# A change to a kernel

A Trainium2 kernel in Tile for eight cores. Each change is traced through the code before it is run; then its result is given, and at the end why.

## The inputs

From the reference program:

~~~python
kernel_name = 'mk_conv_preact_d2_conv_nhwc768_00b6f5'
~~~

The reference program's inputs, by name, type and shape, before any split over the cores:

~~~text
x: bfloat16 [4, 32, 32, 768]
L0_conv_Wq: bfloat16 [768, 768]
L0_conv_bq: bfloat16 [768]
L0_conv_Wk: bfloat16 [768, 768]
L0_conv_bk: bfloat16 [768]
L0_conv_Wv: bfloat16 [768, 768]
L0_conv_bv: bfloat16 [768]
L0_conv_Wp: bfloat16 [768, 768]
L0_conv_bp: bfloat16 [768]
L0_conv_rel_h: bfloat16 [63, 64]
L0_conv_rel_w: bfloat16 [63, 64]
L1_conv_w_qkv: bfloat16 [2304, 768]
L1_conv_b_qkv: bfloat16 [2304]
L1_conv_w_pool_q: bfloat16 [3, 3, 1, 64]
L1_conv_w_pool_k: bfloat16 [3, 3, 1, 64]
L1_conv_w_pool_v: bfloat16 [3, 3, 1, 64]
L1_conv_g_q: bfloat16 [64]
L1_conv_b_q: bfloat16 [64]
L1_conv_g_k: bfloat16 [64]
L1_conv_b_k: bfloat16 [64]
L1_conv_g_v: bfloat16 [64]
L1_conv_b_v: bfloat16 [64]
L1_conv_rel_pos_h: bfloat16 [127, 64]
L1_conv_rel_pos_w: bfloat16 [127, 64]
L1_conv_w_proj: bfloat16 [768, 768]
L1_conv_b_proj: bfloat16 [768]
~~~

## The kernel

This version passes the check below. Parts that the changes do not touch are left out, as marked.

~~~python
import numpy as np
import ml_dtypes
import concourse.tile as tile
from concourse import bass, mybir
from concourse.libnrt import (
    PhysicalAddress,
    TRN2_NUM_CORES_PER_NODE,
    get_dma_mask_from_physical,
    logical_to_physical_core_id,
)
from concourse.kernels.custom_comms.operand import DstId, remote_transfer
BF = mybir.dt.bfloat16
F32 = mybir.dt.float32
ACT = mybir.ActivationFunctionType
ALU = mybir.AluOpType
AX = mybir.AxisListType
POOL = mybir.EngineType.Pool
SP = mybir.EngineType.SP
NODE = TRN2_NUM_CORES_PER_NODE
C = 768
NCT = 6
TOK = 1024
NPAIR = 3
EPS = 1e-5
SAFE = (1e-20, 1e20)
CHUNKS = ([(0, 512), (512, 256), (768, 128), (896, 128)], [(0, 384), (384, 256), (640, 128), (768, 128), (896, 128)])
BANKS = {"s": 3, "o": 2, "cv": 3}
PIECES = [[3, 3], [3, 3], [3, 3], [4, 2]]
def input_shard_spec():
    b = ("core_a", "core_b")
    return {
        "x": (b, None, None, None),
        "L0_conv_Wq": (None, "hbm"),
        "L0_conv_Wk": (None, "hbm"),
        "L0_conv_Wv": (None, "hbm"),
        "L0_conv_bq": ("hbm",),
        "L0_conv_bk": ("hbm",),
        "L0_conv_bv": ("hbm",),
        "L0_conv_Wp": ("hbm", None),
        "L1_conv_w_proj": ("hbm", None),
        "L1_conv_b_proj": ("hbm",),
    }
def _constants():
    bf = ml_dtypes.bfloat16
    ident = np.eye(128, dtype=np.float32).astype(bf)
    anti = np.zeros((128, 64), np.float32)
    for j in range(63):
        anti[j, 62 - j] = 1.0
    t = np.arange(TOK)
    oh = np.zeros((64, TOK), np.float32)
    oh[t // 32, t] = 1.0
    oh[32 + t % 32, t] = 1.0
    g = np.arange(384) // 24
    gm = (g[:, None] == g[None, :]).astype(np.float32)
    gm = np.ascontiguousarray(gm.reshape(3, 128, 3, 128).transpose(1, 0, 2, 3))
    cen = np.tile(np.eye(64, dtype=np.float32) - 1.0 / 64.0, (2, 1))
    return ident, anti.astype(bf), oh.astype(bf), gm.astype(bf), cen.astype(np.float32)
def _peer(arm, rank):
    log = arm.logical
    pd = logical_to_physical_core_id(log - log % 8 + rank, 0, trn_type="TRN2")
    pa = PhysicalAddress.from_phys(pd)
    return DstId(rid=pa.rid, pnc=pa.pnc), get_dma_mask_from_physical(arm.pa.phys, pd)
def _arrivals(arm):
    phys = [logical_to_physical_core_id(arm.logical + r, 0, trn_type="TRN2") for r in range(8)]
    return sum(bin(get_dma_mask_from_physical(p, phys[0])).count("1") for p in phys)
def kernel(tc, ins, outs):
    nc = tc.nc
    out = outs[0]
    pid = nc.partition_id()
    unsafe = _pass(tc, ins, out, pid % 2, False)
    with tc.If(unsafe > 0):
        _pass(tc, ins, out, pid % 2, True)
def _pass(tc, ins, out, hf, true_max):
    nc = tc.nc
    mm = nc.tensor.matmul
    act = nc.scalar.activation
    vec = nc.vector
    tg = "t" if true_max else "f"
    ident_np, anti_np, oh_np, gm_np, cen_np = _constants()
    with (
        tc.sbuf_pool(name="const", bufs=1) as cp,
        tc.sbuf_pool(name="work", bufs=1) as wp,
        tc.sbuf_pool(name="rot", bufs=2) as rp,
        tc.psum_pool(name="ps", bufs=1) as psp,
    ):
        def bank(tag, shape, dt=F32, name=None):
            return psp.tile(shape, dt, name=name or tag, tag=tag, bufs=BANKS[tag])
        nc.scalar.preload_act_table_set("natural_log_exp_and_others")
        epst = cp.tile([128, 1], F32, name="epst")
        vec.memset(epst[:], EPS)
        xv = ins["x"][:].rearrange("b h w c -> (b h w) c").rearrange("(t p) c -> p t c", p=128)
        xtok = wp.tile([128, 8, C], BF, name="xtok", tag="xn")
        ident = cp.tile([128, 128], BF, name="ident")
        nc.sync.dma_start(out=ident[:], in_=nc.inline_tensor(ident_np, name=tg + "c_ident")[:])
        for i in range(4):
            nc.sync.dma_start(out=xtok[:, 2 * i:2 * i + 2, :], in_=xv[:, 2 * i:2 * i + 2, :])
        gm = cp.tile([128, 3, 3, 128], BF, name="gm")
        nc.sync.dma_start(out=gm[:], in_=nc.inline_tensor(gm_np, name=tg + "c_gm")[:])
        ones = cp.tile([128, 1], BF, name="ones")
        vec.memset(ones[:], 1.0)
        w0 = {}
        for k in ("q", "k", "v"):
            w0[k] = wp.tile([128, NCT, 384], BF, name="w0" + k, tag="w0" + k)
        def load0(k):
            nc.sync.dma_start(out=w0[k][:], in_=ins["L0_conv_W" + k][:].rearrange("(t p) n -> p t n", p=128))
        def small(name, eng, src, cols, pat, **kw):
            raw = cp.tile([128, cols], BF, name=name)
            eng.dma_start(out=raw[:], in_=src.rearrange(pat, **kw))
            return raw
        anti = cp.tile([128, 64], BF, name="anti")
        nc.sync.dma_start(out=anti[:], in_=nc.inline_tensor(anti_np, name=tg + "c_anti")[:])
        def rel_raw(name, eng, src):
            r = cp.tile([63, 2, 64], BF, name=name)
            for j in range(2):
                eng.dma_start(out=r[:, j, :], in_=src[0:63, :])
            return r
        rels = {"h0": rel_raw("relh0", nc.sync, ins["L0_conv_rel_h"][:]), "w0": rel_raw("relw0", nc.sync, ins["L0_conv_rel_w"][:])}
        load0("q")
        bq0 = small("bq0", nc.sync, ins["L0_conv_bq"][:], 3, "(t p) -> p t", p=128)
        bk0 = small("bk0", nc.sync, ins["L0_conv_bk"][:], 3, "(t p) -> p t", p=128)
        load0("k")
        QA = wp.tile([128, 6, TOK], BF, name="QA")
        KA = wp.tile([128, 6, TOK], BF, name="KA")
        oh = nc.inline_tensor(oh_np, name=tg + "c_oh")
        for h in range(2):
            sl = slice(64, 128) if h % 2 == 0 else slice(0, 64)
            nc.sync.dma_start(out=KA[sl, h::2, :], in_=oh[:].unsqueeze(1).to_broadcast([64, 3, TOK]))
        load0("v")
        bv0 = small("bv0", nc.sync, ins["L0_conv_bv"][:], 3, "(t p) -> p t", p=128)
        bp0 = small("bp0", nc.sync, ins["L0_conv_bp"][:], 6, "(t p) -> p t", p=128)
        wp0 = wp.tile([128, NPAIR, C], BF, name="wp0")
        nc.sync.dma_start(out=wp0[:], in_=ins["L0_conv_Wp"][:].rearrange("(t p) n -> p t n", p=128))
        wq1r = wp.tile([128, 3, 3, C], BF, name="wq1r", tag="A")
        for t in range(3):
            nc.sync.dma_start(
                out=wq1r[:, t],
                in_=ins["L1_conv_w_qkv"][bass.ds(hf * 384 + t * 768, 384), :].rearrange("(a p) c -> p a c", p=128),
            )
        wp1r = wp.tile([128, 3, 2, 384], BF, name="wp1r", tag="B")
        for j, off in enumerate((hf * 384, 384 - hf * 384)):
            nc.sync.dma_start(
                out=wp1r[:, :, j, :],
                in_=ins["L1_conv_w_proj"][:, bass.ds(off, 384)].rearrange("(a p) c -> p a c", p=128),
            )
        rels["h1"] = rel_raw("relh1", nc.gpsimd, ins["L1_conv_rel_pos_h"][:])
        rels["w1"] = rel_raw("relw1", nc.gpsimd, ins["L1_conv_rel_pos_w"][:])
        bp1 = small("bp1", nc.gpsimd, ins["L1_conv_b_proj"][:], 3, "(t p) -> p t", p=128)
        b1 = []
        for t, nm in enumerate("qkv"):
            raw = cp.tile([128, 6], BF, name="b1" + nm)
            for j in range(2):
                nc.gpsimd.dma_start(out=raw[64 * j:64 * j + 64, :],
                                  in_=ins["L1_conv_b_qkv"][bass.ds(hf * 384 + t * 768, 384)].rearrange("(a p) -> p a", p=64))
            b1.append(raw)
        def vec64(name):
            raw = cp.tile([128, 1], BF, name=name)
            for j in range(2):
                nc.gpsimd.dma_start(out=raw[64 * j:64 * j + 64, :], in_=ins[name][:].rearrange("(p o) -> p o", o=1))
            return raw
        gq, gk, gv = (vec64("L1_conv_g_" + k) for k in "qkv")
        lbq, lbk, lbv = (vec64("L1_conv_b_" + k) for k in "qkv")
        cen = cp.tile([128, 64], F32, name="cen")
        nc.gpsimd.dma_start(out=cen[:], in_=nc.inline_tensor(cen_np, name=tg + "c_cen")[:])
        D = cp.tile([128, 3, 3, 128], BF, name="D")
        DS = cp.tile([128, 3, 2, 2, 64], BF, name="DS")
        nc.gpsimd.memset(DS[:], 0.0)
        lo, hi = slice(0, 64), slice(64, 128)
        wcs = []
        for t, k in enumerate("qkv"):
            raw = cp.tile([128, 9], BF, name="wc" + k)
            for j in range(2):
                nc.gpsimd.dma_start(
                    out=raw[64 * j:64 * j + 64, :],
                    in_=ins["L1_conv_w_pool_" + k][:].rearrange("a b o c -> c (a b o)"),
                )
            wcs.append(raw)
        tabs = {}
        for k in ("h0", "w0", "h1", "w1"):
            tabs[k] = cp.tile([128, 160], BF, name="tab" + k)
            vec.memset(tabs[k][:], 0.0)
        V0 = wp.tile([128, 8, 6, 65], BF, name="V0")
        nc.gpsimd.memset(V0[:, :, :, 64:65], 1.0)
        gqf, gkf = (cp.tile([128, 1], F32, name=n) for n in ("gqf", "gkf"))
        def conv_weights():
            nc.gpsimd.tensor_copy(gqf[:], gq[:])
            nc.gpsimd.tensor_copy(gkf[:], gk[:])
            for t in range(3):
                f = wcs[t]
                for dy in range(3):
                    for src, dst, dx in ((lo, lo, 1), (hi, lo, 2), (lo, hi, 0), (hi, hi, 1)):
                        nc.gpsimd.tensor_scalar_mul(D[src, t, dy, dst], cen[src, :], f[src, 3 * dy + dx:3 * dy + dx + 1])
                    for cd, dx in ((0, 2), (1, 0)):
                        src = hi if dy == 1 else lo
                        nc.gpsimd.tensor_scalar_mul(DS[src, t, cd, dy // 2, :], cen[src, :], f[src, 3 * dy + dx:3 * dy + dx + 1])
        flip = [0]
        def evac_bias(o, i, b):
            flip[0] ^= 1
            if flip[0]:
                vec.tensor_scalar(o, i, b, None, ALU.add)
            else:
                act(o, i, ACT.Identity, bias=b, scale=1.0)
        def evac(o, i, on_act=None):
            flip[0] ^= 1
            if flip[0] if on_act is None else not on_act:
                vec.tensor_copy(o, i)
            else:
                act(o, i, ACT.Copy)
        def build_table(name, raw, base):
            tab = tabs[name]
            ps = bank("cv", [128, 64], F32, "tps")
            behind(mm(ps[:, 0:63], raw[:].rearrange("p a d -> p (a d)"), anti[0:63, 0:63], start=True, stop=True), anchor[0])
            act(tab[0:64, base + 64:base + 127], ps[0:64, 0:63], ACT.Copy, scale=8.0)
            act(tab[64:128, base:base + 63], ps[64:128, 0:63], ACT.Copy, scale=8.0)
            return tab
        def relative(QP, th, tw):
            RH = rp.tile([128, NPAIR, TOK], BF, name="RH", tag="P", bufs=3)
            RW = rp.tile([128, NPAIR, TOK], BF, name="RW", tag="P", bufs=3)
            QV = QP[:].rearrange("p h (a b) -> p h a b", b=32)
            for g0 in range(0, 32, 5):
                n = min(5, 32 - g0)
                ph = bank("s", [128, 5, NPAIR, 32], F32, "relh")
                for i in range(n):
# ... lines 223 to 226 left out
                for i in range(n):
                    s = 31 - (g0 + i)
                    mm(pw[:, i], tw[:, s:s + 128], QV[:, :, :, g0 + i], start=True, stop=True)
                evac(RW[:].rearrange("p h (a b) -> p b h a", b=32)[:, g0:g0 + n], pw[:, 0:n])
            nc.sync.dma_start(out=QA[64:96, 0::2, :], in_=RH[64:96])
            nc.sync.dma_start(out=QA[96:128, 0::2, :], in_=RW[96:128])
            nc.sync.dma_start(out=QA[0:32, 1::2, :], in_=RH[0:32])
            nc.sync.dma_start(out=QA[32:64, 1::2, :], in_=RW[32:64])
        def split_pair(eng, dst, src, p, sl):
            eng.tensor_copy(dst[0:64, 2 * p, sl], src[0:64])
            eng.tensor_copy(dst[64:128, 2 * p + 1, sl], src[64:128])
        def inv_sqrt(v):
            act(v, v, ACT.Ln, bias=epst[:], scale=1.0)
            return act(v, v, ACT.Exp, scale=-0.5)
        anchor = [None]
        def gn_coeffs(sums, n):
            sp = rp.tile([128, 2, 3, 2, 2], BF, name="gsp", tag="gsp")
            vec.tensor_copy(sp[:, 0], sums)
            vec.tensor_tensor(sp[:, 1], sums, sp[:, 0], ALU.subtract)
            ps = bank("cv", [128, 3, 2, 2], F32, "gps")
            for s in range(3):
                ts = [(t, k) for t in range(3) if abs(t - s) <= 1 for k in range(2)]
                for i, (t, k) in enumerate(ts):
                    m = mm(ps[:, s], gm[:, t, s, :], sp[:, k, t], start=i == 0, stop=i == len(ts) - 1)
            ps = ps[:].rearrange("p s a v -> p (s a) v")
            anchor[0] = m
            ng = rp.tile([128, NCT], F32, name="ng", tag="ng")
            vec.tensor_scalar(ng[:], ps[:, :, 0], -1.0 / n, None, ALU.mult)
            sq = rp.tile([128, NCT], F32, name="gsq", tag="gsq")
            vec.tensor_tensor(sq[:], ng[:], ng[:], ALU.mult)
            r = rp.tile([128, NCT], F32, name="gr", tag="gr")
            vec.scalar_tensor_tensor(r[:], ps[:, :, 1], 1.0 / n, sq[:], ALU.mult, ALU.subtract)
            vec.tensor_scalar(r[:], r[:], 0.0, None, ALU.max)
            inv_sqrt(r[:])
            return r, ng
        def normalise(dst, src, r, ng, sl):
            nmr = rp.tile([128, NCT], F32, name="gnmr", tag="gnmr")
            for ct in range(NCT):
                if ct == 1:
                    vec.tensor_tensor(nmr[:], ng[:], r[:], ALU.mult)
                k = ct % 3 * 2 + ct // 3
                if ct % 3 == 2:
                    act(dst[:, ct, sl], src[:, ct, sl], ACT.Identity, bias=nmr[:, k:k + 1], scale=r[:, k:k + 1])
                else:
                    vec.tensor_scalar(dst[:, ct, sl], src[:, ct, sl], ng[:, k:k + 1], r[:, k:k + 1], ALU.add, ALU.mult)
        turned = [None]
        rall = cp.tile([128, 2, 6, 8], F32, name="rall")
        def attention(L, V, fill, finish, keys):
            OT = wp.tile([128, NPAIR * TOK], BF, name=f"OT{L}", tag="OT")
            order = [(c, h) for c in range(len(CHUNKS[L])) for h in range(6)]
            P = {}
            O = {}
            def scores(i):
                c, h = order[i]
                t0, n = CHUNKS[L][c]
                P[i] = rp.tile([128, 8, n], BF, name="P", tag="P", bufs=3)
# ... lines 283 to 285 left out
                def block(k0):
                    s = bank("s", [128, per, n], F32, "S")
                    for j in range(per):
                        mm(s[:, j], keys(h, k0 + j), QA[:, h, t0:t0 + n], start=True, stop=True)
                    act(P[i][:, k0:k0 + per, :], s[:], ACT.Exp, scale=0.125)
                return [lambda k0=k0: block(k0) for k0 in range(0, 8, per)]
            def shifted_scores(p, h, t0, n):
                for q0 in range(0, n, 128):
# ... lines 294 to 296 left out
                    m = rp.tile([128, 2], F32, name="m", tag="m")
# ... lines 298 to 301 left out
                    e = rp.tile([128, 8, 128], BF, name="e", tag="kp")
# ... lines 303 to 308 left out
            def values(i):
# ... lines 310 to 312 left out
                if h % 2 == 0:
                    O[c, h // 2] = rp.tile([128, nq, 2, 64], BF, name="O", tag="O", bufs=2)
                o = O[c, h // 2]
                box = []
                def av(qt):
                    if not box:
                        box.append(bank("o", [128, nq, 65], F32, "po"))
                    for kt in range(8):
                        mm(box[0][:, qt], P[i][:, kt, qt * 128:(qt + 1) * 128], V[:, kt, h, :], start=kt == 0, stop=kt == 7)
                def norm():
                    po = box[0]
                    r = rall[:, L, h, t0 // 128:t0 // 128 + nq]
                    vec.reciprocal(r, po[:, :, 64])
                    vec.tensor_tensor(o[:, :, h % 2, :], po[:, :, 0:64], r.unsqueeze(2).to_broadcast([128, nq, 64]), ALU.mult)
                def last():
                    av(nq - 1)
                    norm()
                return [lambda qt=qt: av(qt) for qt in range(nq - 1)] + [last]
            def turn(i):
                c, h = order[i]
                t0, n = CHUNKS[L][c]
                o, p = O[c, h // 2], h // 2
                pt = bank("o" if L == 1 and c == 0 else "cv", [128, n], BF, "pt")
                for qt in range(n // 128):
                    nc.tensor.transpose(pt[:, qt * 128:(qt + 1) * 128], o[:, qt].rearrange("p a d -> p (a d)"), ident[:])
                dst = OT[:, NPAIR * t0 + p * n:NPAIR * t0 + (p + 1) * n]
                if L == 0:
                    turned[0] = vec.tensor_scalar(dst, pt[:], bv0[:, p:p + 1], None, ALU.add)
                else:
                    turned[0] = vec.scalar_tensor_tensor(dst, pt[:], gv[:], QR[:, p, t0:t0 + n], ALU.mult, ALU.add)
            queue = {}
            def merge(i, first, blocks):
                for f in first:
                    f()
# ... lines 347 to 356 left out
            def after(i):
                c, h = order[i]
                s = i + 1 if h == 5 else i + 2
                if h % 2 == 1:
                    queue.setdefault(s, []).append(lambda: turn(i))
                if h == 5:
                    for d, fs in finish(OT, c).items():
                        queue.setdefault(s + d, []).extend(fs)
# ... lines 365 to 394 left out
        def behind(later, earlier):
            tc.add_manual_dep(later.ins, earlier.ins.name,
                              mybir.DependencyInfo(mybir.DependencyClass.NoSync, mybir.DependencyReason.DATA), reason="order")
        def warm(src, n, cols, anchor=None):
            w = bank("cv", [128, 512], F32, "warm")
            for _ in range(n):
                m = mm(w[:, 0:cols], src[:, 0:128], src[:, 0:cols], start=True, stop=True)
                if anchor is not None:
                    behind(m, anchor)
                anchor = m
        xT = wp.tile([128, NCT, TOK], BF, name="xT")
        wsrc = cp.tile([128, 512], BF, name="wsrc")
        vec.memset(wsrc[:], 0.0)
        warm(wsrc, 5, 512)
        def turn_x(tt, anchor=None):
            pt = bank("s", [128, NCT, 128], BF, "xt")
            for ct in range(NCT):
                t = nc.tensor.transpose(pt[:, ct], xtok[:, tt, ct * 128:(ct + 1) * 128], ident[:])
                if anchor is not None:
                    behind(t, anchor)
            evac(xT[:, :, tt * 128:(tt + 1) * 128], pt[:], on_act=True)
        gsum = bank("cv", [128, 3, 2, 2, 8], F32, "gsum")
        for g in range(4):
            xs = rp.tile([128, 2, C], BF, name="xs", tag="P", bufs=3)
            for j in range(2):
                tt = 2 * g + j
                vec.tensor_tensor(xs[:, j], xtok[:, tt], xtok[:, tt], ALU.mult)
                if g < 3:
                    turn_x(tt)
                for k, src in enumerate((xtok[:, tt], xs[:, j])):
                    for ct in range(NCT):
                        m = mm(gsum[:, ct % 3, ct // 3, k, tt:tt + 1], src[:, ct * 128:(ct + 1) * 128], ones[:], start=True, stop=True)
        sums = rp.tile([128, 3, 2, 2], F32, name="sums", tag="sums")
        vec.tensor_reduce(sums[:], gsum[:], AX.X, ALU.add)
        for tt in (6, 7):
            turn_x(tt, m)
        g0 = gn_coeffs(sums[:], 24.0 * TOK)
        xn = wp.tile([128, NCT, TOK], BF, name="xn0", tag="xn")
        for c in range(2):
            normalise(xn, xT, *g0, slice(c * 512, (c + 1) * 512))
            if c == 0:
                th0 = build_table("h0", rels["h0"], 0)
                tw0 = build_table("w0", rels["w0"], 32)
                warm(wsrc, 3, 512, anchor[0])
        def project(tag, w, cols, x, c):
            ps = bank(tag, [128, 512], F32, "pj0")
            for ct in range(NCT):
                mm(ps[:], w[:, ct, cols], x[:, ct, c * 512:(c + 1) * 512], start=ct == 0, stop=ct == NCT - 1)
            return ps
        QP0 = wp.tile([128, NPAIR, TOK], BF, name="QP0", tag="QP")
        for c in range(2):
# ... lines 446 to 450 left out
        def key0(p, c):
            sl = slice(c * 512, (c + 1) * 512)
            ps = project("cv", w0["k"], slice(p * 128, (p + 1) * 128), xn, c)
            kp = rp.tile([128, 512], BF, name="kp", tag="kp")
            evac_bias(kp[:], ps[:], bk0[:, p:p + 1])
            split_pair(vec, KA, kp[:], p, sl)
        def val0(tt):
            ps = bank("cv", [128, 384], F32, "pv")
            for ct in range(NCT):
                mm(ps[:], xn[:, ct, tt * 128:(tt + 1) * 128], w0["v"][:, ct, :], start=ct == 0, stop=ct == NCT - 1)
            vec.tensor_copy(V0[:, tt, :, 0:64], ps[:].rearrange("p (h d) -> p h d", d=64))
        relative(QP0, th0, tw0)
# ... lines 463 to 466 left out
        def bias_x():
            for ct in range(NCT):
                vec.tensor_scalar(xT[:, ct], xT[:, ct], bp0[:, ct:ct + 1], None, ALU.add)
        wq1T = wp.tile([128, NCT, 1152], BF, name="wq1T")
        wp1T = wp.tile([128, NCT, 384], BF, name="wp1T")
        def tr_wq(t, ct2, on_act, anchor):
            pt = bank("cv", [128, 2, 384], BF, "wt")
            for j in range(2):
                for a in range(3):
                    m = nc.tensor.transpose(pt[:, j, a * 128:(a + 1) * 128], wq1r[:, t, a, (ct2 + j) * 128:(ct2 + j + 1) * 128], ident[:])
                    if anchor is not None:
                        behind(m, anchor)
            evac(wq1T[:, ct2:ct2 + 2, t * 384:(t + 1) * 384], pt[:], on_act=on_act)
        def tr_wp(ct2, on_act):
            pt = bank("cv", [128, 2, 384], BF, "wt2")
            for j in range(2):
                ct = ct2 + j
                for a in range(3):
                    nc.tensor.transpose(pt[:, j, a * 128:(a + 1) * 128],
                                        wp1r[:, a, ct // 3, (ct % 3) * 128:(ct % 3 + 1) * 128], ident[:])
            evac(wp1T[:, ct2:ct2 + 2, :], pt[:], on_act=on_act)
        def wq_steps(t, on_act=False, anchor=None):
            return [lambda ct2=ct2: tr_wq(t, ct2, on_act, anchor) for ct2 in range(0, NCT, 2)]
        tab1 = []
        def tables1():
            tab1.extend((build_table("h1", rels["h1"], 0), build_table("w1", rels["w1"], 32)))
        fill0 = {
            0: [lambda tt=tt: val0(tt) for tt in range(4, 8)],
            1: [lambda c=c: key0(1, c) for c in range(2)],
            2: [lambda c=c: key0(2, c) for c in range(2)],
            3: [conv_weights, bias_x],
            7: wq_steps(0),
            8: [lambda ct2=ct2: tr_wp(ct2, False) for ct2 in range(0, NCT, 2)],
            9: [tables1],
        }
        RCV = wp.tile([128, NCT * TOK], BF, name="RCV")
        RO = wp.tile([128, NPAIR * TOK], BF, name="RO")
        LAST = len(CHUNKS[1]) - 1
        G = [nc.dram_tensor(f"{tg}gather{j}", [8, 128, 384], BF)[:] for j in range(7)]
        GS = wp.tile([128, 8, 384], BF, name="GS")
        G.append(GS[:].rearrange("p r n -> r p n"))
        ok = wp.tile([128, 1], F32, name="ok")
        oks = wp.tile([128, 8, 1], F32, name="oks")
        acc = xT
        st1 = cp.tile([128, NCT, len(CHUNKS[0]), 6], F32, name="st1")
        with tc.collective(
            replica_groups=[list(range(8))],
            shared_outs=[RCV[:], RO[:], GS[:], oks[:]] + G[:7],
            sems=sum(len(p) for p in PIECES) + len(CHUNKS[1]) + 8 + 1,
        ) as cc:
            sem = iter(cc.sems)
            def send(s, mk):
                for arm in tc.SwitchCoreId([POOL], n=NODE):
                    to, src, dst = mk(arm.logical % 8)
                    did, mask = _peer(arm, to)
                    cc.remote_dma_fused([
                        remote_transfer(dst_ids=[did], dma_engine_mask=mask, remote_sem=s.sem, src=src, dst=dst)
                    ])
            lastpp = [None]
            def finish0(OT, c):
                t0, n = CHUNKS[0][c]
                sl = slice(t0, t0 + n)
                early, late = [], []
                ct0 = 0
                for k in PIECES[c]:
                    snd = rp.tile([128, k, n], BF, name="snd", tag="snd", bufs=2) if c < len(CHUNKS[0]) - 1 else wp.tile([128, k, n], BF, name=f"snd{ct0}")
                    dst = RCV[:, NCT * t0 + ct0 * n:NCT * t0 + (ct0 + k) * n]
                    s = next(sem)
                    a = acc[:, ct0:ct0 + k, sl]
                    def part(j, snd=snd, ct0=ct0):
                        ps = bank("cv", [128, n], F32, "pp")
                        for p in range(NPAIR):
                            o = NPAIR * t0 + p * n
                            lastpp[0] = mm(ps[:], wp0[:, p, (ct0 + j) * 128:(ct0 + j + 1) * 128], OT[:, o:o + n], start=p == 0, stop=p == NPAIR - 1)
                        evac(snd[:, j], ps[:], on_act=True if c == len(CHUNKS[0]) - 1 else None)
                    def go(snd=snd, dst=dst, s=s, a=a):
                        send(s, lambda r: (r ^ 1, snd[:].rearrange("p k n -> p (k n)"), dst))
                        (nc.gpsimd if c >= 2 else vec).tensor_tensor(a, a, snd[:], ALU.add)
                    def recv(k=k, dst=dst, s=s, a=a):
                        cc.wait_inc(s, 16, acquire=[dst])
                        vec.tensor_tensor(a, a, dst.rearrange("p (k n) -> p k n", k=k), ALU.add)
                    def stats(ct):
                        vec.bn_stats(st1[:, ct, c], acc[:, ct, sl])
                    early += [lambda j=j, f=part: f(j) for j in range(k)] + [go]
                    late += [recv] + [lambda ct=ct0 + j, f=stats: f(ct) for j in range(k)]
                    ct0 += k
                plan = {0: early}
                for i, f in enumerate(late):
                    plan.setdefault(3 + (i + 1) // 2, []).append(f)
                return plan
            attention(0, V0, fill0, finish0, lambda h, kt: KA[:, h, kt * 128:(kt + 1) * 128])
            mv = rp.tile([128, 3, 2, 2], F32, name="mv", tag="mv")
            for t in range(NCT):
                vec.bn_aggr(mv[:, t % 3, t // 3], st1[:, t])
            sq1 = rp.tile([128, 3, 2], F32, name="sq1", tag="sq1")
            vec.tensor_tensor(sq1[:], mv[:, :, :, 0], mv[:, :, :, 0], ALU.mult)
            vec.tensor_tensor(mv[:, :, :, 1], mv[:, :, :, 1], sq1[:], ALU.add)
            for f in wq_steps(1, True, lastpp[0]) + wq_steps(2, True, lastpp[0]):
                f()
            g1 = gn_coeffs(mv[:], 24.0)
            xn1 = wp.tile([128, NCT, TOK], BF, name="xn1", tag="xn")
            warm(wsrc, 4, 512, anchor[0])
            normalise(xn1, acc, *g1, slice(0, TOK))
            QP1 = wp.tile([128, NPAIR, TOK], BF, name="QP1", tag="QP")
            QR = wp.tile([128, NPAIR, TOK], BF, name="QR", tag="A")
            pads = []
            for tag in ("xa", "w0k", "w0v", "w0q"):
                x = wp.tile([128, 3, 34, 16], BF, name="pad" + tag, tag=tag)
                nc.gpsimd.memset(x[:], 0.0)
                pads.append([x[:, j] for j in range(3)])
            units = [(0, h) for h in range(6)]
            for p in range(NPAIR):
                units += [(1, 2 * p), (1, 2 * p + 1), (2, 2 * p), (2, 2 * p + 1)]
            cvs, yys = {}, {}
# ... lines 581 to 595 left out
            def unit_conv(u):
# ... lines 597 to 607 left out
                sq = rp.tile([128, 8, 64], BF, name="sq", tag="sq")
                y = pc[:].rearrange("p a (f d) -> p (a f) d", d=64)
                act(sq[:], y, ACT.Square, scale=0.125)
                rs = rp.tile([128, 8], F32, name="rs", tag="rs")
                vec.tensor_reduce(rs[:], sq[:], AX.X, ALU.add)
                cvs[u] = y, rs
            def unit_scale(u):
                t, h = units[u]
                y, rs = cvs.pop(u)
                scaled[0] = inv_sqrt(rs[:])
                rb = rs[:].unsqueeze(2).to_broadcast([128, 8, 64])
                if t == 2:
                    scaled[1] = vec.tensor_tensor(V0[:, :, h, 0:64], y, rb, ALU.mult)
                    return
                if h % 2 == 0:
                    yys[t, h // 2] = rp.tile([128, 8, 2, 64], BF, name="yy", tag="yy")
                scaled[1] = vec.tensor_tensor(yys[t, h // 2][:, :, h % 2, :], y, rb, ALU.mult)
# ... lines 625 to 634 left out
                def tok(ap):
                    return ap.rearrange("p (b m f) -> p b m f", b=4, f=2)
# ... lines 637 to 663 left out
            xr = wp.tile([128, 3, TOK], BF, name="xr", tag="B")
            def residual():
                for q in range(3):
                    qr = vec.tensor_scalar(QR[:, q], QP1[:, q], lbv[:], None, ALU.add)
                    r = vec.tensor_scalar(xr[:, q], acc[:, bass.ds(hf * 3 + q, 1), :].squeeze(1), bp1[:, q:q + 1], None, ALU.add)
                    behind(r, qr)
            fill1 = {i: pair_steps(10 + 2 * i, "cv") for i in range(5)}
            fill1[0].append(residual)
            ov = out[:].rearrange("b h w c -> b (h w) c")
            bad = cp.tile([1, 1], mybir.dt.int32, name="bad")
            def finish1(OT, c):
# ... lines 675 to 679 left out
                fin = rp.tile([128, nt, 384], BF, name="fin", tag="snd", bufs=2)
                def swap():
                    send(s1, lambda r: (r ^ 1, OT[:, blk], RO[:, blk]))
                def arrive():
                    cc.wait_inc(s1, 16, acquire=[RO[:, blk]])
                def part(j):
                    ps = bank("cv", [128, 384], F32, "fo")
# ... lines 687 to 703 left out
                def store(j):
                    ts = t0 + j * 128
                    for arm in tc.SwitchCoreId([POOL, SP], n=NODE):
                        if arm.logical % 8 == 0:
                            cc.wait_inc(s2[j], _arrivals(arm), acquire=[GS[:] if c == LAST else G[ts // 128]])
                            for b in range(4):
                                if c in (LAST - 1, LAST - 2):
                                    for h in range(2):
                                        nc.sync.dma_start(out=ov[b, ts:ts + 128, h * 384:(h + 1) * 384], in_=G[ts // 128][2 * b + h])
                                    continue
                                src = GS[:, 2 * b:2 * b + 2, :] if c == LAST else G[ts // 128][2 * b:2 * b + 2].rearrange("h p n -> p h n")
                                dst = ov[b, ts:ts + 128, :].rearrange("p (h n) -> p h n", h=2)
                                nc.sync.dma_start(out=dst, in_=src)
                def check():
                    rr = rall[:].rearrange("p a b c -> p (a b c)")
                    inr = [rp.tile([128, 96], F32, name=f"inr{j}") for j in range(2)]
                    behind(vec.tensor_scalar(inr[0][:], rr, SAFE[0], None, ALU.is_gt), turned[0])
                    behind(vec.tensor_scalar(inr[1][:], rr, SAFE[1], None, ALU.is_lt), turned[0])
                    vec.tensor_tensor(inr[0][:], inr[0][:], inr[1][:], ALU.mult)
                    vec.tensor_reduce(ok[:], inr[0][:], AX.X, ALU.min)
                    s = next(sem)
                    cc.remote_dma_broadcast_einops(oks[:], ok[:], remote_sem=s, repeat="R p f -> S p R f")
                    def judge():
                        cc.wait_inc(s, 16, acquire=[oks[:]])
                        okb = rp.tile([128, 2], BF, name="okb")
                        vec.memset(okb[:, 1:2], 1.0)
                        vec.tensor_reduce(okb[:, 0:1], oks[:], AX.XY, ALU.min)
                        cnt = bank("cv", [1, 1], F32, "cnt")
                        mm(cnt[:], okb[:, 0:1], okb[:, 1:2], start=True, stop=True)
                        vec.tensor_scalar(bad[:], cnt[:], 127.5, None, ALU.is_lt)
                    judges.append(judge)
# ... lines 735 to 748 left out
~~~

## The check

Each version is built for the chip and then run in the instruction-level simulator with its race detector on. The run must end, and the outputs must be finite and agree with the reference within bounds. A version can fail by a data race, a semaphore race, a deadlock, NaN or inf, wrong values, a read of memory that it has not written, or a refusal by the build. The simulator fills memory that was never written with NaN and refuses most reads of bytes that still belong to an earlier tile. Tile gives a tile its slot at its first write; tiles of one tag take their slots in the order in which the code first writes them, while other ready work may be reordered; a deadlock over slots is found when the kernel is built.

## Change 1, to the kernel above

~~~diff
--- before.py
+++ after.py
@@ -22,10 +22,11 @@
 TOK = 1024
 NPAIR = 3
 EPS = 1e-5
+NEAR = ((0, 1), (0, 1, 2), (1, 2))
 SAFE = (1e-20, 1e20)
 CHUNKS = ([(0, 512), (512, 256), (768, 128), (896, 128)], [(0, 384), (384, 256), (640, 128), (768, 128), (896, 128)])
 BANKS = {"s": 3, "o": 2, "cv": 3}
-PIECES = [[3, 3], [3, 3], [3, 3], [4, 2]]
+PIECES = [[3, 3], [3, 3], [3, 3], [6]]
 def input_shard_spec():
     b = ("core_a", "core_b")
     return {
@@ -36,7 +37,6 @@
         "L0_conv_bq": ("hbm",),
         "L0_conv_bk": ("hbm",),
         "L0_conv_bv": ("hbm",),
-        "L0_conv_Wp": ("hbm", None),
         "L1_conv_w_proj": ("hbm", None),
         "L1_conv_b_proj": ("hbm",),
     }
@@ -52,9 +52,10 @@
     oh[32 + t % 32, t] = 1.0
     g = np.arange(384) // 24
     gm = (g[:, None] == g[None, :]).astype(np.float32)
-    gm = np.ascontiguousarray(gm.reshape(3, 128, 3, 128).transpose(1, 0, 2, 3))
+    gm = gm.reshape(3, 128, 3, 128).transpose(0, 2, 1, 3)
+    gm = np.ascontiguousarray(np.stack([gm[t, s] for s in range(3) for t in NEAR[s]]).transpose(1, 0, 2))
     cen = np.tile(np.eye(64, dtype=np.float32) - 1.0 / 64.0, (2, 1))
-    return ident, anti.astype(bf), oh.astype(bf), gm.astype(bf), cen.astype(np.float32)
+    return ident, anti.astype(bf), oh.astype(bf), gm.astype(np.float32), cen.astype(np.float32)
 def _peer(arm, rank):
     log = arm.logical
     pd = logical_to_physical_core_id(log - log % 8 + rank, 0, trn_type="TRN2")
@@ -88,13 +89,15 @@
         nc.scalar.preload_act_table_set("natural_log_exp_and_others")
         epst = cp.tile([128, 1], F32, name="epst")
         vec.memset(epst[:], EPS)
+        mhalf = cp.tile([128, 8], F32, name="mhalf")
+        vec.memset(mhalf[:], -0.5)
         xv = ins["x"][:].rearrange("b h w c -> (b h w) c").rearrange("(t p) c -> p t c", p=128)
         xtok = wp.tile([128, 8, C], BF, name="xtok", tag="xn")
         ident = cp.tile([128, 128], BF, name="ident")
         nc.sync.dma_start(out=ident[:], in_=nc.inline_tensor(ident_np, name=tg + "c_ident")[:])
         for i in range(4):
             nc.sync.dma_start(out=xtok[:, 2 * i:2 * i + 2, :], in_=xv[:, 2 * i:2 * i + 2, :])
-        gm = cp.tile([128, 3, 3, 128], BF, name="gm")
+        gm = cp.tile([128, 7, 128], F32, name="gm")
         nc.sync.dma_start(out=gm[:], in_=nc.inline_tensor(gm_np, name=tg + "c_gm")[:])
         ones = cp.tile([128, 1], BF, name="ones")
         vec.memset(ones[:], 1.0)
@@ -128,8 +131,11 @@
         load0("v")
         bv0 = small("bv0", nc.sync, ins["L0_conv_bv"][:], 3, "(t p) -> p t", p=128)
         bp0 = small("bp0", nc.sync, ins["L0_conv_bp"][:], 6, "(t p) -> p t", p=128)
-        wp0 = wp.tile([128, NPAIR, C], BF, name="wp0")
-        nc.sync.dma_start(out=wp0[:], in_=ins["L0_conv_Wp"][:].rearrange("(t p) n -> p t n", p=128))
+        wp0 = wp.tile([128, 2 * NPAIR, C], BF, name="wp0")
+        def load_wp(j):
+            src = ins["L0_conv_Wp"][bass.ds(hf * 384, 384) if j == 0 else bass.ds(384 - hf * 384, 384), :]
+            nc.sync.dma_start(out=wp0[:, 3 * j:3 * j + 3, :], in_=src.rearrange("(t p) n -> p t n", p=128))
+        load_wp(0)
         wq1r = wp.tile([128, 3, 3, C], BF, name="wq1r", tag="A")
         for t in range(3):
             nc.sync.dma_start(
@@ -142,6 +148,7 @@
                 out=wp1r[:, :, j, :],
                 in_=ins["L1_conv_w_proj"][:, bass.ds(off, 384)].rearrange("(a p) c -> p a c", p=128),
             )
+        load_wp(1)
         rels["h1"] = rel_raw("relh1", nc.gpsimd, ins["L1_conv_rel_pos_h"][:])
         rels["w1"] = rel_raw("relw1", nc.gpsimd, ins["L1_conv_rel_pos_w"][:])
         bp1 = small("bp1", nc.gpsimd, ins["L1_conv_b_proj"][:], 3, "(t p) -> p t", p=128)
@@ -163,7 +170,7 @@
         nc.gpsimd.dma_start(out=cen[:], in_=nc.inline_tensor(cen_np, name=tg + "c_cen")[:])
         D = cp.tile([128, 3, 3, 128], BF, name="D")
         DS = cp.tile([128, 3, 2, 2, 64], BF, name="DS")
-        nc.gpsimd.memset(DS[:], 0.0)
+        vec.memset(DS[:], 0.0)
         lo, hi = slice(0, 64), slice(64, 128)
         wcs = []
         for t, k in enumerate("qkv"):
@@ -202,9 +209,8 @@
         def evac(o, i, on_act=None):
             flip[0] ^= 1
             if flip[0] if on_act is None else not on_act:
-                vec.tensor_copy(o, i)
-            else:
-                act(o, i, ACT.Copy)
+                return vec.tensor_copy(o, i)
+            return act(o, i, ACT.Copy)
         def build_table(name, raw, base):
             tab = tabs[name]
             ps = bank("cv", [128, 64], F32, "tps")
@@ -239,25 +245,21 @@
             act(v, v, ACT.Ln, bias=epst[:], scale=1.0)
             return act(v, v, ACT.Exp, scale=-0.5)
         anchor = [None]
-        def gn_coeffs(sums, n):
-            sp = rp.tile([128, 2, 3, 2, 2], BF, name="gsp", tag="gsp")
-            vec.tensor_copy(sp[:, 0], sums)
-            vec.tensor_tensor(sp[:, 1], sums, sp[:, 0], ALU.subtract)
-            ps = bank("cv", [128, 3, 2, 2], F32, "gps")
+        def over_groups(ps, parts, first=0):
             for s in range(3):
-                ts = [(t, k) for t in range(3) if abs(t - s) <= 1 for k in range(2)]
-                for i, (t, k) in enumerate(ts):
-                    m = mm(ps[:, s], gm[:, t, s, :], sp[:, k, t], start=i == 0, stop=i == len(ts) - 1)
-            ps = ps[:].rearrange("p s a v -> p (s a) v")
-            anchor[0] = m
-            ng = rp.tile([128, NCT], F32, name="ng", tag="ng")
-            vec.tensor_scalar(ng[:], ps[:, :, 0], -1.0 / n, None, ALU.mult)
-            sq = rp.tile([128, NCT], F32, name="gsq", tag="gsq")
+                for i, v in enumerate(parts):
+                    for j, t in enumerate(NEAR[s]):
+                        k = sum(len(x) for x in NEAR[:s]) + j
+                        m = mm(ps[:, s], gm[:, k, :], v[:, t], start=i == 0 and j == 0, stop=i == len(parts) - 1 and j == len(NEAR[s]) - 1)
+            return m
+        def gn_coeffs(sx, cm, second):
+            sq, e, r, ng = (rp.tile([128, NCT], F32, name=n, tag=n) for n in ("gsq", "ge", "gr", "ng"))
+            vec.tensor_scalar(ng[:], sx, -cm, None, ALU.mult)
+            second(e[:])
             vec.tensor_tensor(sq[:], ng[:], ng[:], ALU.mult)
-            r = rp.tile([128, NCT], F32, name="gr", tag="gr")
-            vec.scalar_tensor_tensor(r[:], ps[:, :, 1], 1.0 / n, sq[:], ALU.mult, ALU.subtract)
-            vec.tensor_scalar(r[:], r[:], 0.0, None, ALU.max)
-            inv_sqrt(r[:])
+            vec.tensor_tensor(r[:], e[:], sq[:], ALU.subtract)
+            vec.tensor_scalar(r[:], r[:], EPS, None, ALU.max)
+            nc.gpsimd.tensor_tensor(r[:], r[:], mhalf[:, 0:NCT], ALU.pow)
             return r, ng
         def normalise(dst, src, r, ng, sl):
             nmr = rp.tile([128, NCT], F32, name="gnmr", tag="gnmr")
@@ -403,8 +405,7 @@
                     behind(m, anchor)
                 anchor = m
         xT = wp.tile([128, NCT, TOK], BF, name="xT")
-        wsrc = cp.tile([128, 512], BF, name="wsrc")
-        vec.memset(wsrc[:], 0.0)
+        wsrc = DS[:].rearrange("p t c k d -> p (t c k d)")
         warm(wsrc, 5, 512)
         def turn_x(tt, anchor=None):
             pt = bank("s", [128, NCT, 128], BF, "xt")
@@ -428,7 +429,11 @@
         vec.tensor_reduce(sums[:], gsum[:], AX.X, ALU.add)
         for tt in (6, 7):
             turn_x(tt, m)
-        g0 = gn_coeffs(sums[:], 24.0 * TOK)
+        gps0 = bank("cv", [128, 3, 2, 2], F32, "gps")
+        anchor[0] = over_groups(gps0, [sums[:]])
+        gv0 = gps0[:].rearrange("p s a v -> p (s a) v")
+        N = 24.0 * TOK
+        g0 = gn_coeffs(gv0[:, :, 0], 1.0 / N, lambda e: vec.tensor_scalar(e, gv0[:, :, 1], 1.0 / N, EPS, ALU.mult, ALU.add))
         xn = wp.tile([128, NCT, TOK], BF, name="xn0", tag="xn")
         for c in range(2):
             normalise(xn, xT, *g0, slice(c * 512, (c + 1) * 512))
@@ -469,14 +474,14 @@
                 vec.tensor_scalar(xT[:, ct], xT[:, ct], bp0[:, ct:ct + 1], None, ALU.add)
         wq1T = wp.tile([128, NCT, 1152], BF, name="wq1T")
         wp1T = wp.tile([128, NCT, 384], BF, name="wp1T")
-        def tr_wq(t, ct2, on_act, anchor):
-            pt = bank("cv", [128, 2, 384], BF, "wt")
+        def tr_wq(t, ct2, on_act, anchor, tag="cv"):
+            pt = bank(tag, [128, 2, 384], BF, "wt")
             for j in range(2):
                 for a in range(3):
                     m = nc.tensor.transpose(pt[:, j, a * 128:(a + 1) * 128], wq1r[:, t, a, (ct2 + j) * 128:(ct2 + j + 1) * 128], ident[:])
                     if anchor is not None:
                         behind(m, anchor)
-            evac(wq1T[:, ct2:ct2 + 2, t * 384:(t + 1) * 384], pt[:], on_act=on_act)
+            return evac(wq1T[:, ct2:ct2 + 2, t * 384:(t + 1) * 384], pt[:], on_act=on_act)
         def tr_wp(ct2, on_act):
             pt = bank("cv", [128, 2, 384], BF, "wt2")
             for j in range(2):
@@ -499,7 +504,7 @@
             8: [lambda ct2=ct2: tr_wp(ct2, False) for ct2 in range(0, NCT, 2)],
             9: [tables1],
         }
-        RCV = wp.tile([128, NCT * TOK], BF, name="RCV")
+        RCV = wp.tile([128, NCT * TOK - NPAIR * CHUNKS[0][-1][1]], BF, name="RCV")
         RO = wp.tile([128, NPAIR * TOK], BF, name="RO")
         LAST = len(CHUNKS[1]) - 1
         G = [nc.dram_tensor(f"{tg}gather{j}", [8, 128, 384], BF)[:] for j in range(7)]
@@ -508,7 +513,7 @@
         ok = wp.tile([128, 1], F32, name="ok")
         oks = wp.tile([128, 8, 1], F32, name="oks")
         acc = xT
-        st1 = cp.tile([128, NCT, len(CHUNKS[0]), 6], F32, name="st1")
+        st1 = cp.tile([128, NCT, len(CHUNKS[0]) - 1, 6], F32, name="st1")
         with tc.collective(
             replica_groups=[list(range(8))],
             shared_outs=[RCV[:], RO[:], GS[:], oks[:]] + G[:7],
@@ -522,14 +527,61 @@
                     cc.remote_dma_fused([
                         remote_transfer(dst_ids=[did], dma_engine_mask=mask, remote_sem=s.sem, src=src, dst=dst)
                     ])
-            lastpp = [None]
+            LAST0 = len(CHUNKS[0]) - 1
+            fresh = rp.tile([128, 3, 2, 6], F32, name="fresh", tag="fresh")
+            prior = rp.tile([128, 3, 2, 6], F32, name="prior", tag="prior")
+            vec.memset(prior[:], 0.0)
+            def prior_sums():
+                mv = rp.tile([128, 3, 2, 2], F32, name="mv", tag="mv")
+                for t in range(NCT):
+                    vec.bn_aggr(mv[:, t % 3, t // 3], st1[:, t])
+                m = CHUNKS[0][LAST0][0]
+                sq1 = rp.tile([128, 3, 2], F32, name="sq1", tag="sq1")
+                vec.tensor_tensor(sq1[:], mv[:, :, :, 0], mv[:, :, :, 0], ALU.mult)
+                vec.tensor_tensor(sq1[:], mv[:, :, :, 1], sq1[:], ALU.add)
+                vec.tensor_scalar(prior[:, :, :, 0], sq1[:], float(m), None, ALU.mult)
+                vec.tensor_scalar(prior[:, :, :, 1], mv[:, :, :, 0], m / 64.0, None, ALU.mult)
+            def finish_last(OT, c):
+                t0, n = CHUNKS[0][c]
+                sl = slice(t0, t0 + n)
+                mine, dst = OT[:, NPAIR * t0:NPAIR * (t0 + n)], RCV[:, NCT * t0:NCT * t0 + NPAIR * n]
+                s = next(sem)
+                pps = {}
+                def own(ct):
+                    pps[ct] = bank("s" if ct < 3 else "cv", [128, n], F32, "pp")
+                    w = slice(ct * 128, (ct + 1) * 128)
+                    mm(pps[ct][:], ident[:], acc[:, ct, sl], start=True, stop=False)
+                    for p in range(NPAIR):
+                        m = mm(pps[ct][:], wp0[:, p, w], mine[:, p * n:(p + 1) * n], start=False, stop=False)
+                    return m
+                def go():
+                    send(s, lambda r: (r ^ 1, mine, dst))
+                def all_own():
+                    for ct in range(NCT):
+                        m = own(ct)
+                    todo = [(t, ct2) for t in (1, 2) for ct2 in range(0, NCT, 2)]
+                    for i, (t, ct2) in enumerate(todo):
+                        e = tr_wq(t, ct2, i % 2 == 1, m, "o")
+                        if i % 2 == 0:
+                            behind(e, turned[0])
+                def arrive():
+                    cc.wait_inc(s, 16, acquire=[dst])
+                    for ct in range(NCT):
+                        w = slice(ct * 128, (ct + 1) * 128)
+                        for p in range(NPAIR):
+                            mm(pps[ct][:], wp0[:, NPAIR + p, w], dst[:, p * n:(p + 1) * n], start=False, stop=p == NPAIR - 1)
+                        vec.bn_stats(fresh[:, ct % 3, ct // 3], pps[ct][:])
+                        act(acc[:, ct, sl], pps[ct][:], ACT.Copy)
+                return {0: [go, prior_sums, all_own, arrive]}
             def finish0(OT, c):
                 t0, n = CHUNKS[0][c]
+                if c == LAST0:
+                    return finish_last(OT, c)
                 sl = slice(t0, t0 + n)
                 early, late = [], []
                 ct0 = 0
                 for k in PIECES[c]:
-                    snd = rp.tile([128, k, n], BF, name="snd", tag="snd", bufs=2) if c < len(CHUNKS[0]) - 1 else wp.tile([128, k, n], BF, name=f"snd{ct0}")
+                    snd = rp.tile([128, k, n], BF, name="snd", tag="snd", bufs=2)
                     dst = RCV[:, NCT * t0 + ct0 * n:NCT * t0 + (ct0 + k) * n]
                     s = next(sem)
                     a = acc[:, ct0:ct0 + k, sl]
@@ -537,8 +589,8 @@
                         ps = bank("cv", [128, n], F32, "pp")
                         for p in range(NPAIR):
                             o = NPAIR * t0 + p * n
-                            lastpp[0] = mm(ps[:], wp0[:, p, (ct0 + j) * 128:(ct0 + j + 1) * 128], OT[:, o:o + n], start=p == 0, stop=p == NPAIR - 1)
-                        evac(snd[:, j], ps[:], on_act=True if c == len(CHUNKS[0]) - 1 else None)
+                            mm(ps[:], wp0[:, p, (ct0 + j) * 128:(ct0 + j + 1) * 128], OT[:, o:o + n], start=p == 0, stop=p == NPAIR - 1)
+                        evac(snd[:, j], ps[:])
                     def go(snd=snd, dst=dst, s=s, a=a):
                         send(s, lambda r: (r ^ 1, snd[:].rearrange("p k n -> p (k n)"), dst))
                         (nc.gpsimd if c >= 2 else vec).tensor_tensor(a, a, snd[:], ALU.add)
@@ -555,15 +607,16 @@
                     plan.setdefault(3 + (i + 1) // 2, []).append(f)
                 return plan
             attention(0, V0, fill0, finish0, lambda h, kt: KA[:, h, kt * 128:(kt + 1) * 128])
-            mv = rp.tile([128, 3, 2, 2], F32, name="mv", tag="mv")
-            for t in range(NCT):
-                vec.bn_aggr(mv[:, t % 3, t // 3], st1[:, t])
-            sq1 = rp.tile([128, 3, 2], F32, name="sq1", tag="sq1")
-            vec.tensor_tensor(sq1[:], mv[:, :, :, 0], mv[:, :, :, 0], ALU.mult)
-            vec.tensor_tensor(mv[:, :, :, 1], mv[:, :, :, 1], sq1[:], ALU.add)
-            for f in wq_steps(1, True, lastpp[0]) + wq_steps(2, True, lastpp[0]):
-                f()
-            g1 = gn_coeffs(mv[:], 24.0)
+            halves = fresh[:].rearrange("p t a (e v) -> p (t a) e v", e=2)
+            vec.scalar_tensor_tensor(halves[:, :, :, 0], halves[:, :, :, 1], 64.0, halves[:, :, :, 1], ALU.mult, ALU.mult)
+            gps1 = bank("o", [128, 3, 2, 6], F32, "gps")
+            anchor[0] = over_groups(gps1, [prior[:], fresh[:]])
+            R = rp.tile([128, NCT, 3], F32, name="R", tag="R")
+            vec.tensor_reduce(R[:], gps1[:].rearrange("p s a (e v) -> p (s a) v e", e=2), AX.X, ALU.add)
+            def second(e):
+                vec.scalar_tensor_tensor(e, R[:, :, 0], N * EPS, R[:, :, 2], ALU.add, ALU.add)
+                vec.tensor_scalar(e, e, 1.0 / N, None, ALU.mult)
+            g1 = gn_coeffs(R[:, :, 1], 64.0 / N, second)
             xn1 = wp.tile([128, NCT, TOK], BF, name="xn1", tag="xn")
             warm(wsrc, 4, 512, anchor[0])
             normalise(xn1, acc, *g1, slice(0, TOK))
@@ -716,7 +769,7 @@
                                 nc.sync.dma_start(out=dst, in_=src)
                 def check():
                     rr = rall[:].rearrange("p a b c -> p (a b c)")
-                    inr = [rp.tile([128, 96], F32, name=f"inr{j}") for j in range(2)]
+                    inr = [rp.tile([128, 96], F32, name=f"inr{j}", bufs=1) for j in range(2)]
                     behind(vec.tensor_scalar(inr[0][:], rr, SAFE[0], None, ALU.is_gt), turned[0])
                     behind(vec.tensor_scalar(inr[1][:], rr, SAFE[1], None, ALU.is_lt), turned[0])
                     vec.tensor_tensor(inr[0][:], inr[0][:], inr[1][:], ALU.mult)
~~~

### Trace

1. The diff in order.
 - `NEAR` is added. The last entry of `PIECES` becomes `[6]`, and `L0_conv_Wp` leaves the shard spec.
 - `gm` becomes seven fp32 blocks. `mhalf` is new. `wp0` doubles to six row blocks, loaded by two `load_wp` calls.
 - The DS memset moves to VectorE, `wsrc` becomes a view of DS, and `evac` returns its instruction.
 - `over_groups` and a new `gn_coeffs` replace the split bf16 sums. The inverse root becomes a GpSimd `ALU.pow`.
 - `tr_wq` takes a tag. `RCV` loses 384 columns and `st1` drops from four chunk slots to three.
 - `prior`, `fresh`, `prior_sums` and `finish_last` are new. The last chunk sends `OT` instead of projected pieces.
 - The tail after attention 0 uses `gps1` and `R`. `inr` gets `bufs=1`.

2. Semaphores. The count is `sum(len(p) for p in PIECES) + ...`, so PIECES now gives 2+2+2+1 = 7. `finish0` takes two for each of chunks 0 to 2, and `finish_last` takes one `next(sem)`: 7. Send and wait use the same `s`, and the wait is for 16. The Trainium skill's DMA page says only the full 16 means all data has landed, and `cc.wait_inc(s, 16, acquire=[dst])` asks for that. This agrees.

3. RCV bounds. The last chunk has t0 = 896, n = 128. `dst` is columns 5376 to 5376+384 = 5760. The new width is 6144 - 3*128 = 5760. Chunk 2 ends at 6*768 + 6*128 = 5376, so there is no overlap.

4. `wp0` rows. Does the peer half multiply the peer's heads? `load_wp(0)` loads rows from `hf * 384`, the core's own heads. `load_wp(1)` loads from `384 - hf * 384`. `own` uses blocks p = 0..2 with `mine`; `arrive` uses blocks 3..5 with the received `dst`. `r ^ 1` flips hf. Earlier chunks still use `wp0[:, p, ...]` with p below 3. This agrees with the removed shard entry, since both halves are now needed.

5. `gm` indices. NEAR lengths are 2, 3, 2. For s = 0, k = 0, 1; for s = 1, k = 2..4; for s = 2, k = 5, 6. The host stack iterates s, then t in NEAR[s], in the same order. Both matmul operands are fp32. Each s is a closed group before the next start, so the start that clears the bank's bits does not disturb a sum that is still accumulating.

6. DS as `wsrc`. Columns are 3*2*2*64 = 768, at least 512. Who writes it before the first `warm`? `vec.memset(DS[:], 0.0)` precedes it. The later `warm(wsrc, 4, ...)` reads convolution weights, but `w` is not read. Closed.

7. PSUM in `finish_last`. `own(0..2)` take three "s" banks and `own(3..5)` three "cv" banks, exactly `BANKS`. These stay open until `arrive`. Does anything in between ask for "s" or "cv"? `tr_wq(t, ct2, i % 2 == 1, m, "o")` uses "o", and `prior_sums` uses no bank. The last `turn` uses "cv", but it is queued before `finish`. The groups occupy separate banks, so `start=True` on one leaves another's bits alone, which is the zero-region rule on the Trainium skill's PSUM page. No slot cycle shows.

8. Second-moment arithmetic. With n = 128, each bn_stats half covers 64 elements, and slot 0 becomes 64*mean². R0 + R2 is then the sum of squares and 64*R1 the sum. `prior` slot 0 is 896*(var + mean²) and slot 1 is 896*mean/64; its other slots are zero from the memset. `second` adds N*EPS and divides by N. The formula agrees with the old one. `mhalf` is fully written before the `pow`. The Trainium skill does not say whether GpSimd takes a pow, so nothing rests on it.

9. Who writes `st1` before `prior_sums`? It reads `vec.bn_aggr(mv[:, t % 3, t // 3], st1[:, t])`, all three chunk slots for each of six t. Writes come from `stats`: `vec.bn_stats(st1[:, ct, c], acc[:, ct, sl])`, queued in the late list of chunks 0 to 2.
 Chunk 2 ends at order index 17 (3*6 - 1), so after(17) has s = 18. With PIECES[2] = [3, 3], late is recv, st0, st1, st2, recv, st3, st4, st5, eight items. `3 + (i + 1) // 2` gives 3, 4, 4, 5, 5, 6, 6, 7. Added to s: 21, 22, 22, 23, 23, 24, 24, 25. Stats of ct = 5 therefore sit at key 25.

10. Where does `prior_sums` sit? The last head is index 23, s = 24. `return {0: [go, prior_sums, all_own, arrive]}` puts it at key 24. The list at 24 reads: st3, st4 (appended by after(17)), turn(23), go, prior_sums, all_own, arrive. Key 25 holds st5 alone. By keys, `prior_sums` is written before the bn_stats of ct = 5, chunk 2.
 Could chunk 0 or 1 be late as well? Chunk 1 has s = 12 and its last key is 19; chunk 0's is 13. Only chunk 2 is affected. Before the change, `bn_aggr` stood after `attention(0, ...)`, when every queue item had been emitted.

11. Could Tile reorder st5 ahead? Dependencies follow the order in which the code writes accesses. The later `bn_stats` into `st1[:, 5, 2]` becomes a write after the `bn_aggr` read, so it is held behind it. Reordering cannot repair the sequence. The loop that drains the queue is in left-out lines of `attention`; the printed keys, 24 below 25, decide unless that loop departs from key order.

12. Effect. `st1` has no memset, and `st1[:, 5, 2]` (six fp32 per partition) has no earlier writer in the first pass. The simulator has NaN there. `bn_aggr` for t = 5 gives a NaN mean and variance in `mv[:, 2, 1]`. These enter `sq1` and `prior[:, 2, 1, :]`, and `over_groups` carries them into `gps1` for s = 1 and s = 2, since NEAR for both contains t = 2. `R`, `e` and `ng` then become NaN. Even if the `max` with EPS removed the NaN from `r`, `ng` still goes into `normalise`.

13. Remaining places. `behind(e, turned[0])` applies only for even i, where `evac` uses VectorE as `turned` does. `arrive` writes `acc[:, ct, sl]` after `own` has read it. `inr` with `bufs=1` has one allocation per name. These close.

14. Weighing. The semaphore count, RCV bounds, PSUM banks and group arithmetic hold. The one fault is the early `prior_sums`: with key-ordered draining it is met on every schedule, and it brings NaN into the second group norm. The reservation is the unprinted drain loop. Forecast: the run would most likely show NaN on the way to the output.

Verdict before the run: it produces NaN or inf (chance of passing: 27 in 100).

### Result

The version read memory that it had not written, or went out of bounds.

~~~text
concourse.bass_interp.WorkerFailure: Worker process crashed during simulation: 5 (exit code 1), 6 (exit code 1)
Worker 5 raised RuntimeError: Attempt to read data for sbuf tensor st1_676 (id: 78) accessed memory that's partially uninitialized
(The other workers' errors are in this exception's `raised`, and on stderr.)
~~~

## Trying a fix

Steps 9 to 12 found this fault. The message's `st1_676` is the `st1` of `bn_aggr`, run on workers 5 and 6; its unwritten part fits `st1[:, 5, 2]`, whose `bn_stats` sits at key 25 while `prior_sums` sits at 24.

~~~diff
--- before.py
+++ after.py
@@ -573,5 +573,5 @@
                         vec.bn_stats(fresh[:, ct % 3, ct // 3], pps[ct][:])
                         act(acc[:, ct, sl], pps[ct][:], ACT.Copy)
-                return {0: [go, prior_sums, all_own, arrive]}
+                return {0: [go], 1: [prior_sums, all_own, arrive]}
             def finish0(OT, c):
                 t0, n = CHUNKS[0][c]
~~~

Key 25 already holds the last `bn_stats` of chunk 2 when `finish_last` appends to it, so `prior_sums` now follows every writer of `st1`. The send stays at 24, and the order among the four steps is kept. That `bn_stats` takes no PSUM bank, so the bank plan is unchanged. The drain loop is left out but likely goes by key, since chunk 2 already uses 25. A second fault behind the crash remains possible. Chance of passing: 80 in 100.

The patched version passed the check.

The run bears out the key order: with `prior_sums` at 25, behind the last `bn_stats`, the read is filled (not run on a chip). The forecast's drain in key order was a guess at left-out lines, and the pass fits it. The patch cures the fault. It also moves `all_own` to key 25; that step does not read `st1`, so by the printed code it need not move. "run on workers 5 and 6" goes too far: the printed error is worker 5's alone.

## Why change 1 failed

Tile takes dependencies in the order in which the code writes the accesses, and here the queue keys set that order. A write queued after its reader waits for the read and cannot supply it. Before the change the aggregation stood after `attention(0, ...)`, with every queued item already emitted. A chip would be harmed too: leftover SBUF bytes would enter `prior` and the second group norm (not run).

The trace in hindsight. The cause was right, the predicted symptom was not. Steps 9 and 10 decided it, and their keys recount correctly.

Step 12's "gives a NaN mean and variance" with the chain that follows it, step 14's "brings NaN into the second group norm" and "show NaN on the way to the output", and the verdict "it produces NaN or inf" are false: the simulator stopped at the read of `st1`, before any value was formed from it.

Steps 11 and 14 left a doubt about the left-out drain loop. The failing run and the patched version's pass together settle it for these two keys: `prior_sums` came before the last `bn_stats` at 24 and follows it at 25. Step 8's open question whether GpSimd takes `ALU.pow` is settled for the build and simulator by the patched version, which keeps it. The patched version showed no second fault.

To carry over. When a reader of a buffer is moved from after a software queue into it, compare its key with the largest key of the queued writers it needs, here 24 against 25. At equal keys the order of appending counts: the patched reader shares key 25 and is appended after the writer. If an uninitialised part remains, expect this simulator to refuse most such reads before any NaN spreads.
